# A change to a kernel

A Trainium2 kernel in raw Bass. Each change is traced through the code before it is run; then its result is given, and at the end why.

## The inputs

The reference program's inputs, by name, type and shape:

~~~text
x: float32 [100000, 128]
src: int32 [50000]
dst: int32 [50000]
edge_attr_32: float32 [50000, 32]
edge_type_8: int32 [50000]
L0_gnn_W: float32 [128, 128]
L0_gnn_b: float32 [128]
L1_gnn_weight: float32 [8, 128, 128]
L1_gnn_bias: float32 [128]
L2_gnn_W_enc1: float32 [128, 128]
L2_gnn_b_enc1: float32 [128]
L2_gnn_W_enc2: float32 [128, 64]
L2_gnn_b_enc2: float32 [64]
L2_gnn_W_dec1: float32 [64, 128]
L2_gnn_b_dec1: float32 [128]
L2_gnn_W_dec2: float32 [128, 128]
L2_gnn_b_dec2: float32 [128]
L3_gnn_W_fc: float32 [128, 128]
L3_gnn_W_attn: float32 [1, 288]
~~~

## The kernel

This version passes the check below. Parts that the changes do not touch are left out, as marked.

~~~python
import concourse.bass as bass
from concourse import mybir
from contextlib import ExitStack
F32 = mybir.dt.float32
F16 = mybir.dt.float16
I32 = mybir.dt.int32
ALU = mybir.AluOpType
ACT = mybir.ActivationFunctionType
AX = mybir.AxisListType
N, E, D, H2, DE, R = 100000, 50000, 128, 64, 32, 8
P = 128
EPS = 1e-5
# ... lines 13 to 21 left out
T = 392
LASTP = E // T
LASTN = E - LASTP * T
NPAIR = T // 2
RING = 6
# ... lines 27 to 29 left out
TX = T + 2 * AHEAD
# ... lines 31 to 38 left out
XW1 = P + 4
NCLEAR = NPAIR // 2
NRC = NCLEAR * CW
assert NRC >= NR
def needed(count):
    return not isinstance(count, int) or count > 0
class Count:
    def __init__(self, sem, base):
        self.sem, self.base = sem, base
    def after(self, n):
        return self.base + n
# ... lines 50 to 97 left out
class Pair:
    def __init__(self, r, u):
        while u >= UNROLL:
            r, u = r + 1, u - UNROLL
        while u < 0:
            r, u = r - 1, u + UNROLL
        self.r, self.u = r, u
        self.q = r * UNROLL + u
        self.n = r * (UNROLL // RING) + u // RING
        self.k, self.w = u % RING, u % 2
    def plus(self, d):
        return Pair(self.r, self.u + d)
def pair_loop(eng, *stages):
    most = max(lag for _, lag in stages)
    peeled = max(2, (most + 2 * UNROLL - 1) // UNROLL)
    def at(q):
        for fn, lag in stages:
            if 0 <= q - lag < NPAIR:
                fn(Pair((q - lag) // UNROLL, (q - lag) % UNROLL))
    for q in range(peeled * UNROLL):
        at(q)
    with eng.Fori(peeled, NPAIR // UNROLL) as r:
        for u in range(UNROLL):
            for fn, lag in stages:
                fn(Pair(r, u).plus(-lag) if lag else Pair(r, u))
    for q in range(NPAIR // UNROLL * UNROLL, NPAIR + most):
        at(q)
def uses(k):
    return len(range(k, NPAIR, RING))
def gnn(nc, x, src, dst, ea, et, w_l0, b_l0, w_l1, b_l1, we1, be1, we2, be2, wd1, bd1, wd2, bd2,
        w_fc, w_at, out):
    with ExitStack() as ctx:
        def sb(name, shape, dt=F32):
            return ctx.enter_context(nc.sbuf_tensor(name, shape, dt))
        def dram(name, shape, dt=F32):
            return nc.dram_tensor(name, shape, dt, kind="Internal").ap()
        made = {}
        def phase(family, per, counts, slotted=None, extra={}):
            def count(name, total):
                sem, base = made.get(f"{family}_{name}") or (ctx.enter_context(nc.semaphore(f"{family}_{name}")), 0)
                made[f"{family}_{name}"] = sem, base + total
                return Count(sem, base)
            names = {}
            for n in counts.split():
                name, _, times = n.partition(":")
                names[name] = count(name, per * int(times or 1) + extra.get(name, 0))
            for name, totals in (slotted or {}).items():
                names[name] = [count(f"{name}{i}", n) for i, n in enumerate(totals)]
            return names
        t_src = dram("t_src", (N, D))
        t_xs = dram("t_xs", (NRC, 2 * XW1))
        t_half = t_xs.rearrange("n (h f) -> (n h) f", h=2)
        t_acc = dram("t_acc", (NR, D))
        t_x = dram("t_x", (NR, D))
        t_y = dram("t_y", (N, H2))
        t_yacc = dram("t_yacc", (NRC, H2))
        t_sum = dram("t_sum", (NRC, D))
        t_z = dram("t_z", (T, P, D))
        t_d = dram("t_d", (T, P, D))
# ... lines 157 to 162 stand in the diff
        ioc = sb("ioc", [P, NC], F16)
        iop = sb("iop", [P, P], F16)
        earlier = sb("earlier", [P, 2, 2 * P])
        spare = sb("spare", [P, 2])
        zero = sb("zero", [P, 2 * D])
# ... lines 168 to 191 left out
        typ_f = sb("typ_f", [P, TX])
# ... lines 193 to 197 left out
        dis = [sb("dis_src", [P, NC]), sb("dis_dst", [P, NC])]
        mean_r = sb("mean_r", [P, NC])
        rstd_r = sb("rstd_r", [P, NC])
        ends = sb("ends", [P, 2, RING * 2], I32)
        gidx, didx = (ends[:, i, :].rearrange("p (k c) -> p k c", c=2) for i in range(2))
# ... lines 203 to 209 stand in the diff
        seq = sb("seq", [P, 2, 2, 2 * P])
        junk = sb("junk", [P, 2, 2 * P])
        g = sb("g", [P, RING, 2, D])
        sco = sb("sco", [P, 2, 2, 2])
        est = sb("est", [P, 2, 4, 6])
# ... lines 215 to 222 left out
        xT = sb("xT", [P, 2, 2 * 2 * P])
# ... lines 224 to 226 left out
        KD = K * D
        dense = sb("dense", [P, 15 * KD])
        def area(n):
            return dense[:, n * KD:(n + 1) * KD].rearrange("p (k f) -> p k f", k=K)
# ... lines 231 to 233 left out
        yin = [dense[:, (3 + i) * KD:(3 + i) * KD + K * H2].rearrange("p (k f) -> p k f", k=K) for i in range(3)]
        hb = [sb(f"hb{i}", [P, K, XW1]) for i in range(3)]
# ... lines 236 to 242 left out
        TURN = (1 * 512, 4 * 512)
# ... lines 244 to 246 left out
        zc_view = ps[:, ZC:ZC + KD].rearrange("f (k p) -> f k p", k=K)
# ... lines 248 to 251 left out
        hid_view = ps[:, HC:HC + KD].rearrange("f (k p) -> f k p", k=K)
        dec_view = ps[:, DC:DC + KD].rearrange("p (k f) -> p k f", k=K)
        row = dense[0:1, 13 * KD:13 * KD + 13 * P].rearrange("p (n f) -> p n f", n=13)
# ... lines 255 to 269 left out
        eas = [dense[:, i * EH * DE:(i + 1) * EH * DE].rearrange("p (t d) -> p t d", d=DE) for i in range(4)]
        prod = dense[:, 4 * EH * DE:5 * EH * DE].rearrange("p (t d) -> p t d", d=DE)
        se = sb("se", [P, T])
        xm = dense[:, 0:2 * R * 2 * P].rearrange("p (w r e) -> p w r e", w=2, r=R)
        gn = dense[:, 2 * R * 2 * P:2 * R * 2 * P + RING * 2 * XW1].rearrange("p (k c f) -> p k c f", k=RING, c=2)
# ... lines 275 to 280 stand in the diff
        xs = [dense[:, i * K * W2:(i + 1) * K * W2].rearrange("p (k f) -> p k f", k=K) for i in range(3)]
        x2 = [t[:, :, XW1:XW1 + D] for t in xs]
        h2 = [t[:, :, 0:D] for t in xs]
        ain2 = [dense[:, 3 * K * W2 + i * KD:3 * K * W2 + (i + 1) * KD].rearrange("p (k f) -> p k f", k=K) for i in range(3)]
        YO = 3 * K * W2 + 3 * KD
        yout = [dense[:, YO + i * K * H2:YO + (i + 1) * K * H2].rearrange("p (k f) -> p k f", k=K) for i in range(3)]
        assert YO + 3 * K * H2 <= 12 * KD
        gx = dense[:, 0:RING * 2 * W2].rearrange("p (k c f) -> p k c f", k=RING, c=2)
        scaled2 = dense[:, RING * 2 * W2:RING * 2 * (W2 + D)].rearrange("p (k c f) -> p k c f", k=RING, c=2)
        toty = dense[:, 0:RING * 2 * H2].rearrange("p (k c f) -> p k c f", k=RING, c=2)
        gy = dense[:, RING * 2 * H2:RING * 4 * H2].rearrange("p (k c f) -> p k c f", k=RING, c=2)
        scans = [dense[:, 9 * KD + i * TX:9 * KD + (i + 1) * TX] for i in range(10)]
# ... lines 293 to 306 left out
        carried = sb("carried", [P, 2])
# ... lines 308 to 313 left out
        gs3 = [dense[:, 9 * KD + i * GROUP * H2:9 * KD + (i + 1) * GROUP * H2].rearrange("p (c f) -> p c f", c=GROUP)
               for i in range(SLOTS)]
        gs2 = [t.rearrange("p k c f -> p (k c) f")[:, 0:GROUP, :] for t in (g, tot)] \
            + [xT.rearrange("p w (a f) -> p (w a) f", f=D)]
        below = dense[0:1, 0:(NB + 1) * NGROUP].rearrange("p (b g) -> p b g", b=NB + 1)
        yown = [dense[:, (3 + i) * KD + K * H2:(4 + i) * KD].rearrange("p (k f) -> p k f", k=K) for i in range(3)]
        heads = dense[:, 0:RING * 2 * D].rearrange("p (k c f) -> p k c f", k=RING, c=2)
        fresh = dense[:, RING * 2 * D:2 * RING * 2 * D].rearrange("p (k c f) -> p k c f", k=RING, c=2)
# ... lines 322 to 332 left out
        SP, AC, VE, PE, PO = range(5)
        def rows_of(table, b, p):
            return table[bass.ds(b * BR, p * K), :].rearrange("(p k) f -> p k f", k=K)
        def slots(n):
            return [n * len(range(u, NB + 1, SLOTS)) for u in range(SLOTS)]
        S0 = phase("setup", 1, "ld lde ldk zrow clear zero pad made calc deg hot mm root")
        LN = "copy bn mv var std rs sc "
        A0 = phase("node", NB + 1, LN + "nb h", {"ld": slots(16), "sto": slots(32)})
        EN = "ring kt s cnt mdup sidx mm tot scat:32 "
        GA = {"gath": [32 * len(range(k, NPAIR + AHEAD, RING)) for k in range(RING)]}
        E0 = phase("edge", NPAIR, EN + "hot count", GA, EXTRA)
        C0 = phase("target_degrees", 1, "v close root made shared turned keys kept")
        SW = {"keep": [16 * len(range(k, NPAIR, RING)) for k in range(RING)]}
        GP = {"gath": [32 * len(range(k, NPAIR, RING)) for k in range(RING)]}
        SC = {"scat": [32 * len(range(k, NPAIR, RING)) for k in range(RING)]}
# ... lines 348 to 353 stand in the diff
        E2 = phase("edge", NPAIR, "ring joined bn mv std rs sc nb h", GP)
        R2 = phase("runs", NPAIR, "first second scaled", SW)
        Z2 = phase("last_runs", 1, "made close total last:16")
        GL = {n: [m * len(range(u, NGROUP, SLOTS)) for u in range(SLOTS)] for n, m in (("load", 16), ("scat", 16 * GROUP))}
        G2 = phase("late", NGROUP, "index written2", GL)
        L2 = phase("node", NB + 1, LN + "nb join h sc2 dz scal tr trc mm relu mm2 y",
                   {"ld": slots(16), "lda": slots(16), "sto": slots(16), "stx": slots(16)})
        E3 = phase("edge", NPAIR, "ring", GP)
        R3 = phase("runs", NPAIR, "first second", SW)
        Z3 = phase("last_runs", 1, "made close total last:16")
        G3 = phase("late", NGROUP, "index written3", GL)
        L3 = phase("node", NB + 1, "sc own scal tr trc d1 d1c d2 xb x3",
                   {"ld": slots(16), "lda": slots(32), "sto": slots(16)})
        A3 = phase("node", NPAIR, "ring bn mv std rs nb h tr trc mm z dot e", {"gath": [0] * RING, "sto": [0] * RING})
        AE = phase("attributes", 1, "v", {"ld": [0] * 4})
        M3 = phase("softmax", 1, "v ready pe diff exp")
        B3 = phase("rows", NPAIR, "ring mul run", {"load": [0] * RING})
        R4 = phase("runs", NPAIR, "first second", SC)
        Z4 = phase("last_runs", 1, "made close total last:16")
        def edge_pool(gp, s, table, target, t_out, rows=None):
            def gath(p):
                gp.wait_ge(s["ring"].sem, s["ring"].after(p.q + 1))
                gp.sem_inc(tick, 1)
                for c in range(2):
                    gp.indirect_dma_start(rows[:, p.k, c, :], None, table,
                                          bass.IndirectOffsetOnAxis(ap=gidx[:, p.k, c:c + 1], axis=0)) \
                        .then_inc(s["gath"][p.k].sem, 16)
            if table is not None:
                for q in range(AHEAD):
                    gath(Pair(0, q))
            def body(p):
                if table is not None:
                    gath(p.plus(AHEAD))
# ... lines 387 to 396 left out
            pair_loop(gp, (body, 0))
            if table is not None:
                for q in range(NPAIR, NPAIR + AHEAD):
                    gp.wait_ge(s["gath"][q % RING].sem, s["gath"][q % RING].after(32 * (q // RING + 1)))
            gp.wait_ge(s["scat"].sem, s["scat"].after(32 * NPAIR))
        def edge_vector(v, s, gi, key, more=None, early=None, between=None):
            def ring(p):
                if needed(p.q - RING + 1):
                    v.wait_ge(s["scat"].sem, s["scat"].after((p.q - RING + 1) * 32))
                nc.vector.tensor_scalar(gidx[:, p.k, :], gi[:, bass.ds(p.q * 2, 2)], 1.0, None, ALU.mult)
                if more is not None:
                    more(p)
                nc.vector.tensor_scalar(keyr[:, p.k, :], key[:, bass.ds(p.q * 2, 2)], 1.0, None, ALU.mult) \
                    .then_inc(s["ring"].sem, 1)
            for q in range(AHEAD):
                ring(Pair(0, q))
            if early is not None:
                early(Pair(0, 0))
# ... lines 415 to 441 left out
        def edge_tensor(pe, s, width, ready, rows, ring, prologue=None, ahead=None, between=None, after=None):
# ... lines 443 to 472 left out
        def run_pool(gp, s, ready, target, rows, z, total, per=1):
# ... lines 474 to 489 left out
        def late_pool(gp, s, written, runs, target, rows):
            def load(r, u):
# ... lines 492 to 494 left out
                gp.dma_start(rows[u].rearrange("p c f -> p (c f)"),
                             runs[bass.ds((NGROUP - 1) * GE - (r * SLOTS + u) * GE, GE), :].rearrange("(p c) f -> p (c f)", c=GROUP)) \
                    .then_inc(s["load"][u].sem, 16)
                gp.tensor_copy(gq[:, u, :], keyg[:, bass.ds((NGROUP - 1) * GROUP - (r * SLOTS + u) * GROUP, GROUP)]).then_inc(s["index"].sem, 1)
            def begin(r, u):
                gp.wait_ge(s["index"].sem, s["index"].after(r * SLOTS + u + 1))
                gp.sem_inc(tick, 1)
                gp.wait_ge(s["load"][u].sem, s["load"][u].after(r * 16 + 16))
# ... lines 503 to 556 left out
        def run_close_tensor(pe, s, z, totals, width, joined=share):
            pe.wait_ge(s["second"].sem, s["second"].after(NPAIR))
# ... lines 559 to 572 left out
        def edge_stats(v, s, p, tiles, meanwhile):
            if needed(p.q - 1):
                v.wait_ge(s["nb"].sem, s["nb"].after(p.q - 1))
            for j, t in enumerate(tiles):
                i = nc.vector.bn_stats(est[:, p.w, j, :], t)
            i.then_inc(s["bn"].sem, 1)
            v.wait_ge(s["bn"].sem, s["bn"].after(p.q + 1))
            meanwhile(p)
            for j in range(len(tiles)):
                i = nc.vector.bn_aggr(emv[:, p.w, j, :], est[:, p.w, j, :])
            i.then_inc(s["mv"].sem, 1)
# ... lines 584 to 637 left out
        def ln_sync(sp, s, table):
            def load(r, u, p):
# ... lines 640 to 653 left out
        def ln_vector(v, s, d_src):
            def body(r, u, p):
# ... lines 656 to 660 left out
                nc.vector.tensor_scalar(rstd_r[0:p, bass.ds(b * K, K)], rs[0:p, :], 1.0, None, ALU.mult)
                nc.vector.scalar_tensor_tensor(out=mean_r[0:p, bass.ds(b * K, K)], in0=mv[0:p, :, 0], scalar=-1.0,
# ... lines 663 to 677 left out
        def _(sp):
# ... lines 679 to 687 left out
            sp.dma_start(asb[:, :], w_at[0:1, 0:D].to_broadcast([P, D])).then_inc(S0["ld"].sem, 16)
# ... lines 689 to 691 left out
            for row_t, bias in ((b0b, b_l0), (bd2b, bd2)):
                sp.dma_start(row_t[:, :], bias.rearrange("(a n) -> a n", a=1).to_broadcast([P, D])).then_inc(S0["ld"].sem, 16)
            sp.dma_start(aeb[:, :], w_at[0:1, D:D + DE].to_broadcast([P, DE])).then_inc(S0["ld"].sem, 16)
# ... lines 695 to 708 left out
            def clear_sums(i):
                sp.dma_start(t_xs[i * CW:(i + 1) * CW, 0:XW1].rearrange("(p k) f -> p k f", k=8), zrow) \
                    .then_inc(S0["clear"].sem, 16)
            sp.wait_ge(S0["zrow"].sem, S0["zrow"].after(1))
            for i in range(NCLEAR):
                clear_sums(i)
            for table in (t_acc, out):
                sp.dma_start(table[N:NR, :].rearrange("(p c) f -> p (c f)", c=2), zero[:, :]).then_inc(S0["zero"].sem, 16)
            sp.wait_ge(S0["zero"].sem, S0["zero"].after(16 * 2))
# ... lines 718 to 724 stand in the diff
                for lo, hi in ((0, 112), (112, LASTP)):
                    sp.dma_start(eas[i][lo:hi], ea[lo * T:hi * T, :].rearrange("(p t) d -> p t d", t=T)
                                 [:, i * EH:(i + 1) * EH, :]).then_inc(AE["ld"][i].sem, 16)
                n = min(max(LASTN - i * EH, 0), EH)
                if n:
# ... lines 730 to 747 left out
            def conv0_store(r, u, p):
                b = r * SLOTS + u
                sp.wait_ge(L0["res"].sem, L0["res"].after(b + 1))
                sp.dma_start(t_xs[bass.ds(b * BR, p * K), XW1:2 * XW1].rearrange("(p k) f -> p k f", k=K), hb[u][0:p]) \
# ... lines 752 to 755 left out
            def clear(table, rows, paced):
                def body(p):
                    if p.u % 2 == 0:
                        sp.wait_ge(paced.sem, paced.after(p.q + 1))
                        sp.sem_inc(tock, 1)
                        sp.dma_start(table[bass.ds((p.r * UNROLL + p.u) * (CW // 2), CW), :].rearrange("(p k) f -> p k f", k=8),
# ... lines 762 to 768 stand in the diff
                sp.wait_ge(R2["scaled"].sem, R2["scaled"].after(p.q + 1))
                sp.dma_start(t_run2[0:T * P, :].rearrange("(p t) f -> p t f", t=T)[:, bass.ds(p.q * 2, 2), :],
                             scaled2[:, p.k, :, :]).then_inc(R2["keep"][p.k].sem, 16)
            pair_loop(sp, (clear(t_yacc, zrow[:, :, 0:H2], E2["h"]), 0), (keep_runs2, 1))
            sp.wait_ge(CL["zeroed"].sem, CL["zeroed"].after(32 * NCLEAR))
# ... lines 774 to 788 left out
            def enc_sums(r, u, p):
# ... lines 790 to 793 left out
                groups = sp.value_load(need[0:1, bass.ds(b, 1)], min_val=1, max_val=NGROUP)
                sp.wait_ge(G2["written2"].sem, G2["written2"].after(groups))
                sp.sem_inc(tock, 1)
                sp.dma_start(ain2[u][0:p], rows_of(t_sum, NB - b, p)).then_inc(L2["lda"][u].sem, 16)
# ... lines 798 to 807 left out
            def keep_runs3(p):
                sp.wait_ge(R3["second"].sem, R3["second"].after(p.q + 1))
                sp.dma_start(t_run3[0:T * P, :].rearrange("(p t) f -> p t f", t=T)[:, bass.ds(p.q * 2, 2), :],
                             toty[:, p.k, :, :]).then_inc(R3["keep"][p.k].sem, 16)
            pair_loop(sp, (keep_runs3, 0))
            end_phase(sp, SP)
            def dec_sums(r, u, p):
# ... lines 815 to 819 left out
                groups = sp.value_load(need[0:1, bass.ds(b, 1)], min_val=1, max_val=NGROUP)
# ... lines 821 to 850 left out
            def load_rows(p):
                if needed(p.q - RING + 1):
                    sp.wait_ge(B3["run"].sem, B3["run"].after(p.q - RING + 1))
                sp.dma_start(g[:, p.k, :, :], t_z[bass.ds(p.q * 2, 2), :, :].rearrange("c p f -> p c f")) \
                    .then_inc(B3["load"][p.k].sem, 16)
                sp.dma_start(heads[:, p.k, :, :], t_d[bass.ds(p.q * 2, 2), :, :].rearrange("c p f -> p c f")) \
                    .then_inc(B3["load"][p.k].sem, 16)
# ... lines 858 to 860 left out
        def _(gp):
            gp.memset(zrow, 0.0).then_inc(S0["zrow"].sem, 1)
            for t in hb:
                gp.memset(t[:, :, D:XW1], 0.0)
            gp.memset(ident[:, :], 0.0).then_inc(S0["made"].sem, 1)
# ... lines 866 to 1027 left out
        def _(v):
# ... lines 1029 to 1034 left out
            for f, i32 in ((src_f, src_i), (dst_f, dst_i), (typ_f, typ_i)):
# ... lines 1036 to 1038 left out
            for f, hp, hc in ((src_f, hpar[0], hcol[0]), (dst_f, hpar[1], hcol[1])):
# ... lines 1040 to 1044 left out
                link(nc.vector.scalar_tensor_tensor(out=tb[:, :], in0=ta[:, :], scalar=-float(BR), in1=f[:, 0:T],
                                                    op0=ALU.mult, op1=ALU.add))
                floor_div(hp[:, :], tb[:, :], K)
                link(nc.vector.scalar_tensor_tensor(out=tb[:, :], in0=hp[:, :], scalar=-float(K), in1=tb[:, :],
                                                    op0=ALU.mult, op1=ALU.add))
                link(nc.vector.scalar_tensor_tensor(out=hc[:, :], in0=ta[:, :], scalar=float(K), in1=tb[:, :],
                                                    op0=ALU.mult, op1=ALU.add))
            def hot(pair):
                for c in range(2):
# ... lines 1054 to 1057 left out
                    nc.vector.tensor_scalar(oneh_p[:, slot, :], iop[:, :], hpar[0][:, bass.ds(t, 1)], None, ALU.is_equal)
                    nc.vector.tensor_scalar(oneh_c[:, slot, :], ioc[:, :], hcol[0][:, bass.ds(t, 1)], None, ALU.is_equal) \
                        .then_inc(S0["hot"].sem, 1)
            pair_loop(v, (hot, 0))
            v.wait_ge(S0["mm"].sem, S0["mm"].after(T + 1))
            for j in range(2):
                lo = j * NC // 2
                link(nc.vector.tensor_scalar(dis[0][:, lo:lo + NC // 2], ps[:, j * 512:j * 512 + NC // 2],
                                             1.0, None, ALU.add))
# ... lines 1067 to 1072 stand in the diff
            ln_vector(v, A0, dis[0])
            end_phase(v, VE)
            def target_hot(pair):
                if needed(pair.q - 1):
                    v.wait_ge(E0["count"].sem, E0["count"].after(pair.q - 1))
                for c in range(2):
                    t, slot = pair.q * 2 + c, pair.w * 2 + c
                    nc.vector.tensor_scalar(oneh_p[:, slot, :], iop[:, :], hpar[1][:, bass.ds(t, 1)], None, ALU.is_equal)
                    i = nc.vector.tensor_scalar(oneh_c[:, slot, :], ioc[:, :], hcol[1][:, bass.ds(t, 1)], None, ALU.is_equal)
                i.then_inc(E0["hot"].sem, 1)
            def attributes(i):
                n = min(max(LASTN - i * EH, 0), EH)
                v.wait_ge(AE["ld"][i].sem, AE["ld"][i].after(48 if n else 32))
                nc.vector.tensor_tensor(prod[0:LASTP], eas[i][0:LASTP], aeb[0:LASTP, :].rearrange("p (a d) -> p a d", a=1)
                                        .to_broadcast([LASTP, EH, DE]), ALU.mult).then_inc(AE["v"].sem, 1)
# ... lines 1088 to 1090 left out
                if n:
                    nc.vector.tensor_tensor(prod[96:P, 0:n], eas[i][96:P, 0:n], aeb[96:P, :]
                                            .rearrange("p (a d) -> p a d", a=1).to_broadcast([P - 96, n, DE]), ALU.mult) \
# ... lines 1094 to 1103 left out
            def keys_late():
# ... lines 1105 to 1109 left out
                chain(vec.scalar_tensor_tensor(out=ta[:, T - 1:T], in0=nextf[:, 1:2], scalar=float(2 * NR),
                                               in1=dst_f[:, T - 1:T], op0=ALU.mult, op1=ALU.add))
                vec.tensor_scalar(keyi[:, :], ta[:, :], 1.0, None, ALU.mult).then_inc(C0["keys"].sem, 1)
                chain(vec.tensor_scalar(tb[:, :], ta[:, :], float(2 * NR), float(2 * T * P), ALU.is_ge, ALU.mult))
                chain(vec.tensor_tensor(tb[:, :], tb[:, :], tcv[:, :], ALU.add))
                vec.tensor_reduce(nextf[:, 2:3], tb[:, :], AX.X, ALU.min)
                chain(vec.tensor_scalar(nextf[:, 3:4], spare[:, 0:1], float(T * P - N), None, ALU.add))
                vec.tensor_tensor(firsti[:, 0:1], nextf[:, 2:3], nextf[:, 3:4], ALU.min)
            def needs():
                vec = nc.vector
                chain(vec.tensor_copy(lastf[:, :], lastd[:, :, 1]))
                chain(vec.tensor_tensor(below, lastf.rearrange("p (a g) -> p a g", a=1).to_broadcast([1, NB + 1, NGROUP]),
                                        limits.rearrange("p (b a) -> p b a", a=1).to_broadcast([1, NB + 1, NGROUP]),
# ... lines 1123 to 1127 left out
            def e0_between(pair):
                target_hot(pair)
                if isinstance(pair.q, int) and pair.q == 0:
# ... lines 1131 to 1157 left out
            nc.vector.tensor_tensor_reduce(out=junk[:, 0, 0:P], in0=share[:, :], in1=earlier[:, 0, 0:P], scale=1.0,
# ... lines 1159 to 1178 left out
            def conv0_slot(r, u, p):
# ... lines 1180 to 1182 left out
                for slot, kept in ((sc, rstd_r), (nbi, mean_r)):
                    i = nc.vector.tensor_scalar(slot[0:p, u, :], kept[0:p, bass.ds(b * K, K)], 1.0, None, ALU.mult)
                i.then_inc(L0["sc"].sem, 1)
            def conv0_rest(r, u, p):
# ... lines 1187 to 1189 left out
                nc.vector.tensor_scalar(dz[0:p, u, :], dis[0][0:p, bass.ds(b * K, K)], 1.0, None, ALU.mult) \
                    .then_inc(L0["dz"].sem, 1)
                nc.vector.tensor_scalar(hb[u][0:p, :, D], dis[1][0:p, bass.ds(b * K, K)], 1.0, None, ALU.mult)
# ... lines 1193 to 1206 left out
            chain(nc.vector.tensor_copy(carried[:, 0:1], ps[:, 7 * 512:7 * 512 + 1]))
            chain(nc.vector.tensor_tensor_scan(tb[:, :], ta[:, :], hcol[0][:, :], carried[:, 0:1], ALU.mult, ALU.add))
# ... lines 1209 to 1212 left out
            nc.vector.tensor_tensor_reduce(out=ta[:, :], in0=tb[:, :], in1=normd[:, :], scale=1.0, scalar=0.0,
                                           op0=ALU.mult, op1=ALU.add, accum_out=carried[:, 1:2])
            node_loop(v, (conv0_slot, 0), (conv0_rest, 1))
            end_phase(v, VE)
            nc.vector.memset(zrow, 0.0).then_inc(CL["zrow"].sem, 1)
# ... lines 1218 to 1228 stand in the diff
            def mask(p):
# ... lines 1230 to 1237 stand in the diff
                v.wait_ge(E1["back"].sem, E1["back"].after(p.q + 1))
                run_sums(v, R1, p, tot1, *[ps[:, BACK[p.w] + c * P:BACK[p.w] + (c + 1) * P] for c in range(2)], 2)
# ... lines 1240 to 1246 stand in the diff
                if needed(p.q - RING + 1):
                    v.wait_ge(R2["second"].sem, R2["second"].after(p.q - RING + 1))
                nc.vector.tensor_scalar(gidx[:, p.k, :], src_i[:, bass.ds(p.q * 2, 2)], 1.0, None, ALU.mult) \
                    .then_inc(E2["ring"].sem, 1)
            def e2_meanwhile(p):
                nc.vector.tensor_scalar(enorm[:, p.w, :], gx[:, p.k, :, XW1 + D], 1.0, None, ALU.mult)
            def e2_stats(p):
                v.wait_ge(E2["gath"][p.k].sem, E2["gath"][p.k].after(p.n * 32 + 32))
                nc.vector.tensor_tensor(g[:, p.k, :, :], gx[:, p.k, :, 0:D], gx[:, p.k, :, XW1:XW1 + D], ALU.add) \
                    .then_inc(E2["joined"].sem, 1)
                v.wait_ge(E2["joined"].sem, E2["joined"].after(p.q + 1))
                edge_stats(v, E2, p, [g[:, p.k, c, :] for c in range(2)], e2_meanwhile)
# ... lines 1259 to 1268 left out
            pair_loop(v, (e2_ring, 0), (e2_stats, 3), (e2_scales, 4), (e2_sums, 5))
            v.wait_ge(Z2["close"].sem, Z2["close"].after(1))
            nc.vector.tensor_scalar(msg[:, 0, 0, :], ps[:, SUMS:SUMS + D], carried[:, 1:2], None, ALU.mult) \
# ... lines 1272 to 1297 left out
            def norm_of(u, p, width, slot=dsl):
                return slot[0:p, u, :].rearrange("p (k a) -> p k a", a=1).to_broadcast([p, K, width])
            def enc_y(r, u, p):
                b = r * SLOTS + u
                nc.vector.tensor_scalar(dz[0:p, u, :], dis[1][0:p, bass.ds((NB - b) * K, K)], 1.0, None, ALU.mult) \
# ... lines 1303 to 1323 left out
            def dec_scale(r, u, p):
# ... lines 1325 to 1331 left out
                nc.vector.tensor_tensor(yin[u][0:p], yin[u][0:p], dz[0:p, u, :].rearrange("p (k a) -> p k a", a=1)
                                        .to_broadcast([p, K, H2]), ALU.mult).then_inc(L3["scal"].sem, 1)
            def dec_bias(r, u, p):
                v.wait_ge(L3["ld"][u].sem, L3["ld"][u].after(r * 16 + 16))
                nc.vector.tensor_tensor(xin[u][0:p], xin[u][0:p], bd2b[0:p, :].rearrange("p (a f) -> p a f", a=1)
                                        .to_broadcast([p, K, D]), ALU.add).then_inc(L3["xb"].sem, 1)
# ... lines 1338 to 1350 left out
            def score_ring(p):
                lo = p.u % RING * 2
                nc.vector.tensor_scalar(ends[:, :, lo:lo + 6], ends_i[:, :, bass.ds(p.q * 2, 6)], 1.0, None, ALU.mult) \
                    .then_inc(A3["ring"].sem, 1)
            score_ring(Pair(0, 0))
            def meanwhile(p):
                if needed(p.q - 3):
                    score(p.plus(-4))
                if p.u % 3 == 0 and not (isinstance(p.q, int) and p.q + 3 >= NPAIR):
                    score_ring(p.plus(3))
            def scores(p):
# ... lines 1362 to 1364 left out
                for n, (rows, other) in enumerate(((tot, asb), (fresh, vdb))):
                    i = nc.vector.tensor_tensor(junk[:, :, n * D:(n + 1) * D], rows[:, p.k, :, :],
                                                other[:, :].rearrange("p (a f) -> p a f", a=1).to_broadcast([P, 2, D]),
                                                ALU.mult)
                i.then_inc(A3["dot"].sem, 1)
                if isinstance(p.q, int) and p.q >= NPAIR - 4:
                    score(p)
            def score(p):
                v.wait_ge(A3["dot"].sem, A3["dot"].after(p.q + 1))
                nc.vector.tensor_reduce(e_[:, bass.ds(p.q * 2, 2)], junk[:, :, :], AX.X, ALU.add) \
                    .then_inc(A3["e"].sem, 1)
            def score_stats(p):
                v.wait_ge(A3["gath"][p.k].sem, A3["gath"][p.k].after(p.n * 64 + 64))
                edge_stats(v, A3, p, [t[:, p.k, c, :] for t in (g, gd) for c in range(2)],
# ... lines 1379 to 1382 left out
            pair_loop(v, (scores, 4), (score_stats, 0), (score_scales, 1))
# ... lines 1384 to 1387 left out
            def alpha_ring(p):
                if needed(p.q - RING + 1):
                    v.wait_ge(B3["mul"].sem, B3["mul"].after(p.q - RING + 1))
                nc.vector.tensor_scalar(alr[:, p.k, :], alpha[:, bass.ds(p.q * 2, 2)], 1.0, None, ALU.mult) \
                    .then_inc(B3["ring"].sem, 1)
            for q in range(AHEAD):
                alpha_ring(Pair(0, q))
            def b3_sums(p):
                alpha_ring(p.plus(AHEAD))
                v.wait_ge(B3["mul"].sem, B3["mul"].after(p.q + 1))
                run_sums(v, R4, p, tot, msg[:, p.w, 0, :], msg[:, p.w, 1, :])
                v.wait_ge(B3["load"][p.k].sem, B3["load"][p.k].after(p.n * 32 + 32))
# ... lines 1400 to 1402 left out
            pair_loop(v, (b3_sums, 0))
            run_close_vector(v, Z4, msg[:, 0, 0, :], D)
            end_phase(v, VE)
        @block.tensor
        def _(pe):
            pe.wait_ge(S0["made"].sem, S0["made"].after(5))
            pe.wait_ge(S0["ld"].sem, S0["ld"].after(16 * NLD))
            nc.tensor.transpose(ps[:, 2048:2048 + D], wn[:, :], ident[:, :])
# ... lines 1411 to 1416 stand in the diff
                                         oneh_c[:, slot, j * NC // 2:(j + 1) * NC // 2], start=first, stop=False)
                return i
            def close_counts(o):
                for j in range(2):
                    i = nc.tensor.matmul(ps[:, o + j * 512:o + j * 512 + NC // 2], zero16[:, :],
                                         oneh_c[:, 0, j * NC // 2:(j + 1) * NC // 2], start=False, stop=True)
                return i
            def count(p):
                for c in range(2):
                    t = p.q * 2 + c
                    pe.wait_ge(S0["hot"].sem, S0["hot"].after(t + 1))
                    counts(p.w * 2 + c, 0, isinstance(t, int) and t == 0).then_inc(S0["mm"].sem, 1)
            pair_loop(pe, (count, 0))
# ... lines 1430 to 1432 left out
            def target_count(p):
                pe.wait_ge(E0["hot"].sem, E0["hot"].after(p.q + 1))
                for c in range(2):
                    i = counts(p.w * 2 + c, CNT, isinstance(p.q, int) and p.q == 0 and c == 0)
# ... lines 1437 to 1439 left out
            nc.tensor.transpose(ps[:, P:2 * P], dst_f[:, 0:1].to_broadcast([P, P]), ident[:, :])
            nc.tensor.transpose(ps[:, 0:P], dst_f[:, T - 1:T].to_broadcast([P, P]), ident[:, :]) \
                .then_inc(C0["turned"].sem, 1)
            end_phase(pe, PE)
            def conv0_turn(r, u, p):
# ... lines 1445 to 1448 left out
                for k in range(K):
                    i = nc.tensor.transpose(ps[:, k * P:k * P + p], ain[u][0:p, k, :], ident[0:p, 0:p])
# ... lines 1451 to 1462 left out
            node_loop(pe, (conv0_turn, 0), (conv0_mm, 1))
            end_phase(pe, PE)
            def turn(p):
                pe.wait_ge(E1["h"].sem, E1["h"].after(p.q + 1))
                if needed(p.q - 1):
# ... lines 1468 to 1477 stand in the diff
                if needed(p.q - 1):
                    pe.wait_ge(E1["relu"].sem, E1["relu"].after(p.q - 1))
                o = XW + p.w * 512
                for k in range(R):
                    i = nc.tensor.matmul(ps[:, o:o + 2 * P], w1[:, k, :], xm[:, p.w, k, :], start=(k == 0),
                                         stop=(k == R - 1))
                i.then_inc(E1["xw"].sem, 1)
            def turn_back(p):
                pe.wait_ge(E1["relu"].sem, E1["relu"].after(p.q + 1))
                if needed(p.q - 1):
                    pe.wait_ge(R1["second"].sem, R1["second"].after(p.q - 1))
                for c in range(2):
                    o = BACK[p.w] + c * P
                    i = nc.tensor.transpose(ps[:, o:o + P], msg[:, p.w, c, :], ident[:, :])
                i.then_inc(E1["back"].sem, 1)
            pair_loop(pe, (turn, 0), (products, 1), (turn_back, 2))
# ... lines 1494 to 1499 left out
            def enc_turn(r, u, p):
# ... lines 1501 to 1504 left out
                for k in range(K):
                    i = nc.tensor.transpose(ps[:, k * P:k * P + p], ain2[u][0:p, k, :], ident[0:p, 0:p])
# ... lines 1507 to 1528 left out
            def dec_turn(r, u, p):
# ... lines 1530 to 1533 left out
                for j in range(K // 2):
                    i = nc.tensor.transpose(ps[:, j * P:j * P + p], yin[u][0:p, 2 * j:2 * j + 2, :]
                                            .rearrange("p k f -> p (k f)"), ident[0:p, 0:p])
# ... lines 1537 to 1559 left out
            def z_turn(p):
# ... lines 1561 to 1563 left out
                for c in range(2):
                    o = p.w * 512 + c * P
                    i = nc.tensor.transpose(ps[:, o:o + P], g[:, p.k, c, :], ident[:, :])
                i.then_inc(A3["tr"].sem, 1)
            def z_mm(p):
# ... lines 1569 to 1571 left out
                for c in range(2):
                    o = SUMS + p.w * 512 + c * P
                    i = nc.tensor.matmul(ps[:, o:o + P], xT[:, p.w, c * P:(c + 1) * P], wft[:, :], start=True, stop=True)
                i.then_inc(A3["mm"].sem, 1)
            pair_loop(pe, (z_turn, 0), (z_mm, 0))
            end_phase(pe, PE)
            for n, kind in enumerate(TURNS):
                pe.wait_ge(M3["ready"].sem, M3["ready"].after(n + 1))
                if kind == "row":
                    nc.tensor.transpose(ps[0:1, 0:P], col[:, n:n + 1], ident[:, :]).then_inc(M3["pe"].sem, 1)
                else:
                    nc.tensor.transpose(ps[:, 0:1], names["turned"], ident[0:1, 0:1]).then_inc(M3["pe"].sem, 1)
# ... lines 1584 to 1587 left out
        def _(a):
# ... lines 1589 to 1595 left out
            pair_loop(a, (e0_sums, 0))
# ... lines 1597 to 1599 left out
            def turned(signal, b, p, out_t, n, ready, free, func=ACT.Copy, bias=0.0):
# ... lines 1601 to 1617 left out
            def e1_root(p):
                edge_root(a, E1, p, 2)
            def e1_h(p):
                edge_relu(a, E1, p, [(gn[:, p.k, c, 0:D], gn[:, p.k, c, 0:D]) for c in range(2)], ers)
            def turned_out(p):
# ... lines 1623 to 1629 stand in the diff
                    a.wait_ge(E1["back"].sem, E1["back"].after(p.q - 1))
                a.wait_ge(E1["xw"].sem, E1["xw"].after(p.q + 1))
                nc.scalar.activation(msg[:, p.w, :, :], pair_of(XW + p.w * 512), ACT.Relu, bias=b1c[:, :]) \
                    .then_inc(E1["relu"].sem, 1)
            pair_loop(a, (e1_root, 0), (e1_h, 1), (turned_out, 2), (e1_relu, 4))
# ... lines 1635 to 1639 left out
            def e2_scaled(p):
# ... lines 1641 to 1643 left out
                for c in range(2):
                    i = nc.scalar.activation(scaled2[:, p.k, c, :], tot[:, p.k, c, :], ACT.Copy,
                                             scale=normd[:, bass.ds(p.q * 2 + c, 1)])
                i.then_inc(R2["scaled"].sem, 1)
            pair_loop(a, (e2_root, 0), (e2_body, 1), (e2_scaled, 3))
# ... lines 1649 to 1681 left out
            def z_turned(p):
# ... lines 1683 to 1685 left out
                nc.scalar.activation(xT[:, p.w, 0:2 * P], ps[:, p.w * 512:p.w * 512 + 2 * P], ACT.Copy) \
                    .then_inc(A3["trc"].sem, 1)
            def z_out(p):
# ... lines 1689 to 1692 left out
                nc.scalar.activation(tot[:, p.k, :, :], pair_of(SUMS + p.w * 512), ACT.Copy).then_inc(A3["z"].sem, 1)
# ... lines 1694 to 1705 left out
            def weigh(p):
# ... lines 1707 to 1709 left out
                a.wait_ge(B3["load"][p.k].sem, B3["load"][p.k].after(p.n * 32 + 32))
# ... lines 1711 to 1733 left out
~~~

## The check

Each version is built for the chip and then run in the instruction-level simulator with its race detector on. The run must end, and the outputs must be finite and agree with the reference within bounds. A version can fail by a data race, a semaphore race, a deadlock, NaN or inf, wrong values, a read of memory that it has not written, or a refusal by the build. The simulator fills memory that was never written with NaN and refuses most reads of bytes that still belong to an earlier tile. The race detector takes semaphore waits and drains, with what follows from them, as order. Queue order serves between TensorE's matmuls and transposes, except in the row-tile case below; on another engine it does not order a compute instruction's write after an earlier compute instruction's read, whatever the distance. It also counts as data races, when nothing orders them, two engines on one PSUM bank and 32-partition quadrant, reads included; two matmuls from different row tiles of one tiling mode into one bank and quadrant; and two Pool instructions in which different Q7 cores both read or both write the same 16 partitions, the cores being counted from each operand's start partition. A wait on an engine's compute instruction covers its earlier compute instructions. Most reads of SBUF or PSUM bytes last written under another tensor's name are refused, padding included.

## Change 1, to the kernel above

~~~diff
--- before.py
+++ after.py
@@ -157,6 +157,7 @@
         t_run2 = dram("t_run2", (T * P + P, D))
         t_run3 = dram("t_run3", (T * P + P, H2))
         t_key = dram("t_key", (T * P,), I32)
+        t_typ = dram("t_typ", (T, P))
         ps = ctx.enter_context(nc.psum_tensor("ps", [P, 4096], F32))
         ident = sb("ident", [P, P])
         ones = sb("ones", [P, P])
@@ -203,7 +204,6 @@
         sidx = sb("sidx", [P, RING, 2], I32)
         keyr = sb("keyr", [P, RING, 2])
         keyd = sb("keyd", [P, RING, 2])
-        typr = sb("typr", [P, RING, 2])
         alr = sb("alr", [P, RING, 2])
         cnt = sb("cnt", [P, 2, 2])
         mdup = sb("mdup", [P, 2, 2])
@@ -275,6 +275,10 @@
         EG = 2 * R * 2 * P + RING * 2 * XW1
         tot1 = dense[:, EG:EG + RING * 2 * XW1].rearrange("p (k c f) -> p k c f", k=RING, c=2)
         last1 = dense[:, EG + RING * 2 * XW1:EG + (RING * 2 + 1) * XW1]
+        TY = EG + (RING * 2 + 1) * XW1
+        tyrow = dense[:, TY:TY + RING * 2 * P].rearrange("p (k e) -> p k e", k=RING)
+        assert TY + RING * 2 * P <= 13 * KD
+        TQ = T // 4
         gd = dense[:, 0:RING * 2 * D].rearrange("p (k c f) -> p k c f", k=RING, c=2)
         zrow = dense[:, 13 * KD:13 * KD + 8 * XW1].rearrange("p (k f) -> p k f", k=8)
         W2 = 2 * XW1
@@ -348,6 +352,7 @@
         L0 = phase("node", NB + 1, "dz h tr trc mm z xh res sc",
                    {"ld": slots(16), "lda": slots(16), "sto": slots(16)})
         E1 = phase("edge", NPAIR, "ring bn mv std rs nb h tx txc masked xw relu back", GP)
+        TY1 = phase("rows", NPAIR, "", {"load": [16 * len(range(k, NPAIR, RING)) for k in range(RING)]})
         R1 = phase("runs", NPAIR, "first second", SC)
         CL = phase("clear", 1, "zrow zeroed")
         Z1 = phase("last_runs", 1, "made close total last:16")
@@ -718,7 +723,10 @@
             sp.wait_ge(S0["ld"].sem, S0["ld"].after(16 * NLD))
             sp.wait_ge(S0["lde"].sem, S0["lde"].after(16 * 6))
             end_phase(sp, SP)
+            sp.dma_start(t_typ.rearrange("(j t) p -> t j p", j=4), junk[0:TQ, :, :].rearrange("t a (b p) -> t (a b) p", b=2)) \
+                .then_inc(S0["zero"].sem, 16)
             ln_sync(sp, A0, x)
+            sp.wait_ge(S0["zero"].sem, S0["zero"].after(16 * 3))
             sp.wait_ge(S0["clear"].sem, S0["clear"].after(16 * NCLEAR))
             end_phase(sp, SP)
             for i in range(4):
@@ -762,7 +770,12 @@
                                      rows).then_inc(CL["zeroed"].sem, 16)
                 return body
             sp.wait_ge(CL["zrow"].sem, CL["zrow"].after(1))
-            pair_loop(sp, (clear(t_sum, zrow[:, :, 0:D], E1["masked"]), 0))
+            def types(p):
+                if needed(p.q - RING + 1):
+                    sp.wait_ge(E1["masked"].sem, E1["masked"].after(p.q - RING + 1))
+                sp.dma_start(tyrow[:, p.k, :], t_typ[bass.ds(p.q * 2, 2), :].rearrange("(a t) p -> a (t p)", a=1)
+                             .to_broadcast([P, 2 * P])).then_inc(TY1["load"][p.k].sem, 16)
+            pair_loop(sp, (types, 0), (clear(t_sum, zrow[:, :, 0:D], E1["masked"]), RING))
             sp.wait_ge(CL["zeroed"].sem, CL["zeroed"].after(16 * NCLEAR))
             end_phase(sp, SP)
             def keep_runs2(p):
@@ -1067,6 +1080,7 @@
             nc.vector.tensor_copy(w0t[:, :], ps[:, 2048:2048 + D])
             nc.vector.tensor_copy(wft[:, :], ps[:, 2048 + D:2048 + 2 * D])
             nc.vector.tensor_copy(vdb[:, :], ps[:, 2048 + 2 * D:2048 + 3 * D])
+            nc.vector.tensor_copy(junk[0:TQ, :, :], ps[0:TQ, 2560:2560 + 4 * P].rearrange("t (a e) -> t a e", a=2))
             v.wait_ge(S0["root"].sem, S0["root"].after(1))
             link(nc.vector.reciprocal(dis[0][:, :], dis[0][:, :]))
             end_phase(v, VE)
@@ -1218,11 +1232,12 @@
             def e1_ring(p):
                 nc.vector.tensor_scalar(gidx[:, p.k, :], src_i[:, bass.ds(p.q * 2, 2)], 2.0, 1.0, ALU.mult, ALU.add) \
                     .then_inc(E1["ring"].sem, 1)
-            def e1_types(p):
-                nc.vector.tensor_scalar(typr[:, p.k, :], typ_f[:, bass.ds(p.q * 2, 2)], 1.0, None, ALU.mult)
+            def e1_next(p):
+                if not (isinstance(p.q, int) and p.q + 3 >= NPAIR):
+                    e1_ring(p.plus(3))
             def e1_stats(p):
                 v.wait_ge(E1["gath"][p.k].sem, E1["gath"][p.k].after(p.n * 32 + 32))
-                edge_stats(v, E1, p, [gn[:, p.k, c, 0:D] for c in range(2)], e1_types)
+                edge_stats(v, E1, p, [gn[:, p.k, c, 0:D] for c in range(2)], e1_next)
             def e1_scales(p):
                 edge_scales(v, E1, p, 2)
                 edge_bias(E1, p, 2, ers)
@@ -1230,8 +1245,9 @@
                 if needed(p.q - 1):
                     v.wait_ge(E1["xw"].sem, E1["xw"].after(p.q - 1))
                 v.wait_ge(E1["txc"].sem, E1["txc"].after(p.q + 1))
+                v.wait_ge(TY1["load"][p.k].sem, TY1["load"][p.k].after(p.n * 16 + 16))
                 for k in range(R):
-                    i = nc.vector.scalar_tensor_tensor(out=xm[:, p.w, k, :], in0=xT[:, p.w, 2 * P:4 * P], scalar=float(k),
+                    i = nc.vector.scalar_tensor_tensor(out=xm[:, p.w, k, :], in0=tyrow[:, p.k, :], scalar=float(k),
                                                        in1=xT[:, p.w, 0:2 * P], op0=ALU.is_equal, op1=ALU.mult)
                 i.then_inc(E1["masked"].sem, 1)
             def e1_sums(p):
@@ -1240,7 +1256,9 @@
             nc.vector.memset(tot1[:, :, :, D:XW1], 0.0)
             nc.vector.memset(last1[:, D:XW1], 0.0)
             run_start(v, Z1, tot1)
-            pair_loop(v, (e1_stats, 3), (e1_scales, 4), (mask, 6), (e1_sums, 8), (e1_ring, 0))
+            for q in range(3):
+                e1_ring(Pair(0, q))
+            pair_loop(v, (e1_stats, 3), (e1_scales, 4), (mask, 6), (e1_sums, 8))
             run_close_vector(v, Z1, last1[:, 0:D], D)
             end_phase(v, VE)
             def e2_ring(p):
@@ -1411,6 +1429,8 @@
             nc.tensor.transpose(ps[:, 2048 + D:2048 + 2 * D], wfn[:, :], ident[:, :])
             nc.tensor.matmul(ps[:, 2048 + 2 * D:2048 + 3 * D], acol[:, :].to_broadcast([D, P]), wfn[:, :],
                              start=True, stop=True)
+            for j in range(4):
+                nc.tensor.transpose(ps[0:TQ, 2560 + j * P:2560 + (j + 1) * P], typ_f[:, j * TQ:(j + 1) * TQ], ident[:, :])
             def counts(slot, o, first):
                 for j in range(2):
                     i = nc.tensor.matmul(ps[:, o + j * 512:o + j * 512 + NC // 2], oneh_p[:, slot, :],
@@ -1468,10 +1488,7 @@
                     pe.wait_ge(E1["txc"].sem, E1["txc"].after(p.q - 1))
                 for c in range(2):
                     o = TURN[p.w] + c * P
-                    nc.tensor.transpose(ps[:, o:o + P], gn[:, p.k, c, 0:D], ident[:, :])
-                for c in range(2):
-                    o = TURN[p.w] + (2 + c) * P
-                    i = nc.tensor.transpose(ps[:, o:o + P], typr[:, p.k, c:c + 1].to_broadcast([P, P]), ident[:, :])
+                    i = nc.tensor.transpose(ps[:, o:o + P], gn[:, p.k, c, 0:D], ident[:, :])
                 i.then_inc(E1["tx"].sem, 1)
             def products(p):
                 pe.wait_ge(E1["masked"].sem, E1["masked"].after(p.q + 1))
@@ -1623,7 +1640,7 @@
                 if needed(p.q - 1):
                     a.wait_ge(E1["masked"].sem, E1["masked"].after(p.q - 1))
                 a.wait_ge(E1["tx"].sem, E1["tx"].after(p.q + 1))
-                nc.scalar.activation(xT[:, p.w, :], ps[:, TURN[p.w]:TURN[p.w] + 4 * P], ACT.Copy) \
+                nc.scalar.activation(xT[:, p.w, 0:2 * P], ps[:, TURN[p.w]:TURN[p.w] + 2 * P], ACT.Copy) \
                     .then_inc(E1["txc"].sem, 1)
             def e1_relu(p):
                 if needed(p.q - 1):
~~~

### Trace

1. The hunks in order.
 - DRAM `t_typ` (392, 128) is added. SBUF `typr` goes.
 - `tyrow` is a new view of `dense` at TY, six slots of 256 floats. `TQ` is 98.
 - `TY1` takes semaphores `rows_load0..5`.
 - SP writes `t_typ` from `junk` and waits `zero` at 48.
 - SP gets `types`, and `clear` now lags by RING.
 - VectorE copies PSUM 2560..3071 into `junk`.
 - `e1_ring` moves from the last stage to inside `e1_stats`, three pairs ahead.
 - `mask` waits `TY1["load"]` and reads `tyrow`.
 - TensorE transposes `typ_f` four times in setup. `turn` loses its two type transposes.
 - The ScalarE copy shrinks to 2P.

2. Shapes and layout. Chunk j takes `typ_f[:, 98j:98j+98]`, [128, 98], to `ps[0:98, 2560+128j:...]`, [98, 128]. Four chunks fill 2560..3071, which is all of bank 5 and no more. `junk[0:98]` is [98, 2, 256], as is the PSUM view. The store puts typ_f[p, 98j+t] at t_typ[98j+t, p]. For j=0, t=0 that is row 0. For j=3, t=97 it is row 391. `types` reads rows 2q and 2q+1 as 256 floats, so position c*128+p is edge (p, 2q+c), the order that the removed transposes gave. q=195 reads rows 390 and 391, in bounds.

3. Space in `dense`. EG = 4096 + 6*2*132 = 5680. tot1 ends at 7264, last1 at 7396 and tyrow at 8932. K is not printed, but `eas` and `prod` need 5*98*32 = 15680 floats when EH covers a quarter of T, so 15*KD is at least that and KD exceeds 1045. Then 9*KD is above 9405, so `scans` and `zrow` start beyond 8932. SBUF growth is nil. tyrow does not meet the E1 views.

4. Semaphore bases. TY1 adds 16 per use to each `rows_load` slot: 33 uses for slots 0..3, 32 for slots 4 and 5. B3 is built afterwards and takes its base through `made`, so its waits start above these. `mask(0)` waits 16, `mask(6)` waits 32 on slot 0. Can two DMAs on one slot be in flight? types(6) waits masked >= 1, and mask(0) had already waited for load 0. That closes it. `zero` reaches 32, SP waits, and the third DMA lifts it to 48 before the second barrier.

5. Does SP deadlock? types(5) needs no mask. types(6) needs masked 1, and clear(0) in the same trip also needs masked 1. types(100) needs masked 95, clear(94) needs 95. mask(100) needs only load 100. clear(195) comes in the tail at q=201 and needs masked 196, reached without any further type load. No cycle appears.

6. Ring counts. The three `e1_ring` calls give 0..2. stats(0) gives ring 3, stats(100) gives 103, stats(192) gives 195. For 193..195 the integer test suppresses the call. The total is 196, as E1's ring count allows.

7. Does the moved `e1_ring` keep `gn` safe? Formerly step q ran stats(q-3), scales(q-4), mask(q-6), sums(q-8), then ring(q). mask(q-6) waits `E1["txc"]` after q-5, so ScalarE had copied the transpose of pair q-6 and TensorE had finished reading gn slot q%6. Now ring(q) is signalled inside stats(q-3), before mask(q-6). For q=6, ring(6) comes in stats(3), while mask(0) stands later in the same step. Gather 6 writes gn slot 0, which turn(0) reads through `gn[:, p.k, c, 0:D]`.

8. Does another wait cover turn(0)? stats(3) waits `nb` for pairs up to 1 and its own `bn`. scales(1) depends on ScalarE's root(1), and root(1) precedes turned_out(0) in ScalarE's list (root lag 0, h lag 1, turned_out lag 2). scales(2) runs at step 6, after stats(3). So the printed VectorE waits do not imply tx(0). In the middle, ring(100) has mask(93) before it but needs pair 94. The `gath` helper printed in `edge_pool` waits only on `ring`. E1's own Pool body is left out and may hold a wait on `tx`; on the printed lines this reuse has lost its order.

9. Who orders the setup read of `typ_f`? TensorE waits `S0["made"]` 5 and `S0["ld"]` 16*NLD, transposes the weights, runs the acol matmul, and goes straight into the four new transposes. The context is contiguous, with no wait between. `typ_f` is made by VectorE in `for f, i32 in (... (typ_f, typ_i))`. The edge arrays appear to ride on another semaphore, `lde` (SP waits it at 16*6), separate from `ld`.

10. Could `made` cover it? Pool's `memset(ident)` increments `made`, and the other four increments lie in left-out lines. TensorE's first wait that clearly follows VectorE work is `S0["hot"]` in `count`, which comes after the new transposes. An order established later cannot protect an earlier read. The printed lines show no edge from the typ_f conversion to the transposes, a cross-engine SBUF write against a read. The Trainium skill's overview page says the engines run in parallel unless a semaphore stands between them.

11. The consumer side of setup. VectorE waits `mm` after T+1 before the copy into junk. The Trainium skill's TensorE page says that matmuls complete in program order, so the transposes are done by then. The two engines therefore do not meet on bank 5. The `end_phase` stands between the copy and SP's DMA. Whether node-phase code writes `junk` during that DMA is in left-out lines.

12. `turn` still increments `tx` on its last transpose. The ScalarE copy reads 2P, and mask reads only 0:2P of xT. Nothing reads the unwritten half in E1.

13. Weighing. Storage, counts and layout close. Two accesses stay open: TensorE's early read of typ_f against VectorE's write, and gather q into gn against turn(q-6). The first needs no special schedule for a detector to report it; the second turns on Pool lines not printed. Both point to a data race. Unseen `made` increments and the Pool body leave room for a pass.

Verdict before the run: it fails with a data race (chance of passing: 32 in 100).

### Result

The version failed with a data race.

~~~text
RaceCondition: Single-core race (core 0)
WRITE(dense) without proper synchronization with prior op READ(dense) which is PE instruction #4341, but this WRITE is only synchronized with PE instructions through #4340. The current op is SDMA packets on SWDGE queue 0 (qPoolDynamic) engines 0,1,2,3,4,5,6,7,8,9,10,11,12,13,14,15 (#802 on engine 0).
Prior Instruction I-11914 :  PE Matmult wait:S[edge_h]>=1 out=[dt.float32@ps_set+512:[[4096, 128], [1, 128]]] in=[dt.float32@ident_set:[[128, 128], [1, 128]], dt.float32@dense_set+4096:[[19200, 128], [1, 128]]] start_tensor_calc=True stop_tensor_calc=True is_transpose=True tile_size=(128, 128) tile_position=(0, 0) 
Current Instruction I-2704 :  PL DMACopy out=[dt.float32@dense_set+4096:[[19200, 128], [1, 132]]] in=[dt.float32@t_xs_set:[[132, 200000], [1, 132]], dt.int32@ends_set:[[24, 128], [1, 1]], R[Pool_last_index_2702]] queue=qPoolDynamic mode=Copy oob_is_err=True cce_op=AluOpType.bypass single_packet=False ant_dge_precooked=False  update:S[edge_gath0]+=16
~~~

## Trying a fix

Steps 7 and 8 found this. `S[edge_h]>=1` on the prior line marks `turn(0)`, PE #4341; `edge_gath0` and `dense_set+4096` on the current line mark gather 6, c=0. `e1_ring` must wait for `tx` at q-5, as `mask(q-6)` formerly ensured, before signalling `ring`.

~~~diff
--- before.py
+++ after.py
@@ -1231,4 +1231,6 @@
             nc.vector.memset(zrow, 0.0).then_inc(CL["zrow"].sem, 1)
             def e1_ring(p):
+                if needed(p.q - RING + 1):
+                    v.wait_ge(E1["tx"].sem, E1["tx"].after(p.q - RING + 1))
                 nc.vector.tensor_scalar(gidx[:, p.k, :], src_i[:, bass.ds(p.q * 2, 2)], 2.0, 1.0, ALU.mult, ALU.add) \
                     .then_inc(E1["ring"].sem, 1)
~~~

`tx` at q-5 covers both transposes of `turn(q-6)`, and `ring` carries that order to Pool. The wait stands inside `stats(q-3)`, but `turn(q-6)` needs only scales through q-6 and masks through q-8, which VectorE has issued, so no cycle appears. No space or count changes. Left-out Pool and ScalarE lines, or a later race hidden so far, are the remaining risk; the order restored is close to the old one. Chance of passing: 86 in 100.

The patched version passed the check.

The pass confirms that `tx` at q-5, carried by `ring`, orders the reuse of `gn`, in the simulator only, not on a chip. The patch cures the fault and keeps the early ring; `bn_aggr` of stats(q-3) now queues behind that wait. The forecast's "needs only scales through q-6 and masks through q-8" is false: `turn_back(q-9)`, earlier in TensorE's queue, waits `R1["second"]` at q-10, so sums(q-11) is needed too.

## Why change 1 failed

The rule comes from the check and the code: a gather may refill a slot last read by another engine only behind a wait or an explicit drain that implies this reader has finished. Formerly `e1_ring` ran last in its step, behind the `txc` wait of `mask(q-6)`. From pair 8 on it also stood behind the `back` wait of `e1_sums(q-8)`, since `turn_back(q-8)` follows `turn(q-6)` in TensorE's queue. For pairs 6 and 7 the printed lines show only the wait of `mask`. The move put the signal ahead of both waits. The Trainium skill's overview says engines run in parallel unless a semaphore stands between them, so a chip could feed overwritten rows to the transpose; not run.

The trace in hindsight. The verdict was right. Steps 7 and 8 decided it, naming gather 6 against turn(0); step 8 leaned on the unprinted Pool body and scale waits. Step 13 put another suspicion first and is false there: "Both point to a data race". The `typ_f` transposes of steps 9 and 10 stand unchanged in the patched version, so the simulator found them ordered; those steps left room for unprinted `made` increments. Step 5 is false in "clear(195) ... needs masked 196": the wait sits under `if p.u % 2 == 0`, UNROLL is a multiple of RING and so even, which makes `u` odd for pair 195, and it waits for nothing. The last is clear(194), needing 195. The pass also settles for the simulator the `junk` doubt of step 11.

To carry over. When a ring-refill signal moves earlier, list every reader of the refilled slot and check that the signal, or the refill itself, still follows a wait or drain that implies each reader's finish for the pair RING earlier.
